# A change to a kernel

A Trainium2 kernel in raw Bass. Each change is traced through the code before it is run; then its result is given, and at the end why.

## The inputs

From the reference program:

~~~python
kernel_name = 'mk_vit_tower_postln_d1_tok_img256_r4_0890c2'
~~~

The reference program's inputs, by name, type and shape:

~~~text
x: float32 [128, 64, 64, 64]
L0_tok_ln_q_w: float32 [64]
L0_tok_ln_q_b: float32 [64]
L0_tok_Wq: float32 [64, 64]
L0_tok_ln_kv_w: float32 [64]
L0_tok_ln_kv_b: float32 [64]
L0_tok_Wkv: float32 [128, 64]
L0_tok_proj_w: float32 [64, 64]
L0_tok_proj_b: float32 [64]
L0_attn_w_qkv: float32 [64, 192]
L0_attn_w_proj: float32 [64, 64]
L0_attn_b_proj: float32 [64]
L0_attn_slopes: float32 [8]
L0_ffn_router_w: float32 [8, 64]
L0_ffn_w1: float32 [8, 64, 64]
L0_ffn_b1: float32 [8, 64]
L0_ffn_w2: float32 [8, 64, 64]
L0_ffn_b2: float32 [8, 64]
~~~

## The kernel

This version passes the check below. Parts that the changes do not touch are left out, as marked.

~~~python
from contextlib import ExitStack
import concourse.bass as bass
from concourse import mybir
ALU = mybir.AluOpType
ACT = mybir.ActivationFunctionType
AX = mybir.AxisListType.X
F32 = mybir.dt.float32
F16 = mybir.dt.float16
I32 = mybir.dt.int32
def vit_tower_kernel(nc, x, ln_q_w, ln_q_b, Wq, ln_kv_w, ln_kv_b, Wkv, proj_w, proj_b,
                     w_qkv, w_proj, b_proj, slopes, router_w, w1, b1, w2, b2, out):
    P = 128
    B, C, HH, WW = x.shape
    ST = 4
    N = ST * ST
    PX = HH * WW // 2
    HEADS = slopes.shape[0]
    D = C // HEADS
    E = router_w.shape[0]
    SL = 2 * HEADS
    UNITS = B
    TOK_SCALE = float(C) ** -0.5
    ATT_SCALE = float(D) ** -0.5
    EPS = 1e-5
# ... lines 25 to 29 left out
    def done(i, s, lag, per, plus=0):
# ... lines 31 to 35 left out
    def pairs(i, back, per=1):
# ... lines 37 to 39 left out
    def floor0(n):
        return max(0, n) if isinstance(n, int) else n
    def chain(eng, sem, base):
        n = [0]
        def link(ins):
            n[0] += 1
            ins.then_inc(sem, 1)
            eng.wait_ge(sem, base + n[0])
        return link, n
# ... lines 49 to 59 left out
    with ExitStack() as ctx:
        def sb(name, shape, dt=F32):
            return ctx.enter_context(nc.sbuf_tensor(name, shape, dt))
        def sem(name):
            return ctx.enter_context(nc.semaphore(name))
        ps = ctx.enter_context(nc.psum_tensor("ps", [P, 8, 512], F32))
# ... lines 66 to 71 left out
        ident = sb("ident", [P, P])
        centre2 = sb("centre2", [P, P])
# ... lines 74 to 92 left out
        h1 = sb("h1", [P, UNITS, P])
        with ExitStack() as early:
            def sb1(name, shape, dt=F32):
                return early.enter_context(nc.sbuf_tensor(name, shape, dt))
# ... lines 97 to 211 left out
            def _(sp):
                sp.wait_ge(s_zero, 8)
                todo = [
# ... lines 215 to 231 left out
                for dst, src in todo:
                    sp.dma_start(dst, src).then_inc(ld_w, 16)
                assert len(todo) == LOADS
                def load(i, s):
                    sp.wait_ge(lo_done, done(i, s, 1, 2))
                    for b in range(ST):
                        sp.dma_start(xb[:, b * PX // ST:(b + 1) * PX // ST].rearrange("p (a w) -> p a w", w=WW),
                                     xr[bass.ds(i * P, P), s, :, b, :]).then_inc(x_in[s], 16)
# ... lines 240 to 245 left out
            def _(pe):
# ... lines 247 to 252 left out
                nc.tensor.transpose(ps[:, 1, 2 * P:3 * P], qd_tok[:], ident[:]).then_inc(s_pe0, 1)
                pe.wait_ge(s_dve0, 2)
                def step(i, s):
# ... lines 256 to 258 left out
                    def two_pixels(j):
# ... lines 260 to 270 left out
                        for n in (2 * j, 2 * j + 1):
# ... lines 272 to 279 left out
                            mm = nc.tensor.matmul(cv, l, w_h[:, 0:2 * P], start=False, stop=True)
                        mm.then_inc(grp, 1)
# ... lines 282 to 309 left out
                    def attend(r):
# ... lines 311 to 316 left out
                        for j in range(4 * r, 4 * r + 4):
                            mm = nc.tensor.matmul(B7[:, 0:P], vpad[:, s, j * P:(j + 1) * P],
                                                  sm[:, j * P:(j + 1) * P], start=(j == 0),
                                                  stop=(j == SL - 1 and s == 0))
                        if r == 3:
                            if s == 1:
                                pe.wait_ge(sb_done, pairs(i, -1))
                                pe.wait_ge(qd_done, pairs(i, -1))
                                mm = nc.tensor.matmul(B7[:, 0:P], sblk[:], qdm[:], start=False, stop=True)
                            mm.then_inc(o_done, 1)
                    def aggregated():
                        if there(i, s, 2):
# ... lines 329 to 333 left out
                            nc.tensor.transpose(B6[:, 0:P], aggn[:], ident[:]).then_inc(agT_pe, 1)
# ... lines 335 to 374 left out
            def _(act):
# ... lines 376 to 381 left out
                def step(i, s):
# ... lines 383 to 385 left out
                    def pixels_values(j):
# ... lines 387 to 393 left out
                        for n in range(2):
                            for m in range(2):
                                k = 4 * j + 2 * n + m
                                ins = squares(cvw[:, n, m * C:(m + 1) * C], ssq[:, s, k:k + 1])
                        ins.then_inc(cv_done, 1)
                        nc.scalar.activation(vs[:, s, 2 * j * P:(2 * j + 2) * P].rearrange("p (n c) -> p n c", c=P),
                                             cvw[:, :, P:2 * P], ACT.Copy).then_inc(cv_done, 1)
                    def high(half):
                        if there(i, s, -1):
                            act.wait_ge(x_in[o], 16 * ST * (i + 1 if s == 0 else i + 2))
                            act.wait_ge(grp, done(i, s, 1, NS))
                            at = slice(half * PX // 2, (half + 1) * PX // 2)
                            nc.scalar.activation(xh[:, o, at], xb[:, at], ACT.Copy).then_inc(hi_done, 1)
# ... lines 407 to 409 left out
                    if there(i, s, 3):
# ... lines 411 to 414 left out
                        nc.scalar.activation(qT[:, o, :], B6[:, 0:P], ACT.Copy, scale=ATT_SCALE).then_inc(qk_ev, 1)
                        nc.scalar.activation(kT[:, o, :], B6[:, P:2 * P], ACT.Copy).then_inc(qk_ev, 1)
                    if there(i, s, 5):
                        act.wait_ge(lt_done, done(i, s, 5, 1))
                        for m in range(2):
                            ins = squares(lt[:, m * C:(m + 1) * C], ssq[:, o, 2 * N + m:2 * N + m + 1],
                                          l2[:, m * C:(m + 1) * C])
                        ins.then_inc(ln_sq, 1)
                    pixels_values(1)
                    if there(i, s, 3):
                        act.wait_ge(vk_pe, done(i, s, 3, 1))
                        act.wait_ge(lt_done, done(i, s, 5, 1))
                        nc.scalar.activation(
                            vpad[:, o, :].rearrange("p (j w) -> p j w", w=VW)[:, :, 0:D],
                            B6[:, 0:P].rearrange("p (j d) -> p j d", d=D), ACT.Copy).then_inc(vk_ev, 1)
                        if s == 1:
                            act.wait_ge(s_pe, pairs(i, -1))
                            act.wait_ge(kd_done, pairs(i, -1))
                            nc.scalar.activation(vpl[:], B6[:, 0:P], ACT.Copy).then_inc(st_ev, 1)
                            nc.scalar.activation(kpl[:], B6[:, P:2 * P], ACT.Copy).then_inc(st_ev, 1)
                        nc.scalar.activation(htok[:, o, :], B6[:, 2 * P:3 * P], ACT.Copy).then_inc(vk_ev, 1)
                    pixels_values(2)
                    if there(i, s, -1):
# ... lines 438 to 440 left out
                        for m in range(2):
                            ins = squares(B6[:, P + m * C:P + (m + 1) * C],
                                          ssq[:, o, 2 * N + 2 + m:2 * N + 3 + m])
                        ins.then_inc(qp_ev, 1)
                        nc.scalar.activation(h1[:, bass.ds(2 * i + s + 1, 1), :], red[:].unsqueeze(1),
                                             ACT.Copy, scale=1.0 / N).then_inc(rcp_done, 1)
# ... lines 447 to 458 left out
                    if there(i, s, 4):
                        act.wait_ge(o_done, done(i, s, 4, 1))
                        act.wait_ge(pr_done, done(i, s, 5, 1))
                        nc.scalar.activation(oT[:], B7[:, 0:P], ACT.Copy).then_inc(oT_done, 1)
# ... lines 463 to 465 left out
            def _(pool):
# ... lines 467 to 482 left out
                def step(i, s):
                    o = 1 - s
                    if there(i, s, -1):
                        link, n = chain(pool, xs_ch, done(i, s, 0, 3))
                        pool.wait_ge(x_in[o], 16 * ST * (i + 1 if s == 0 else i + 2))
                        pool.wait_ge(xs_done, done(i, s, 0, 1))
                        link(nc.gpsimd.tensor_tensor(xt[:], xb[:, 0:PX // 2], xb[:, PX // 2:PX], ALU.add))
                        link(nc.gpsimd.tensor_tensor(xt[:, 0:PX // 4], xt[:, 0:PX // 4], xt[:, PX // 4:PX // 2],
                                                     ALU.add))
                        xp = xt[:, 0:PX // 4].rearrange("p (k d) -> p d k", d=ST)
                        link(nc.gpsimd.tensor_tensor(xp[:, 0:2, :], xp[:, 0:2, :], xp[:, 2:4, :], ALU.add))
                        pool.wait_ge(qp_pe, done(i, s, 0, 1))
                        pool.wait_ge(rcp_done, done(i, s, 0, 1))
                        nc.gpsimd.tensor_tensor(red[:], xp[:, 0, :], xp[:, 1, :], ALU.add).then_inc(xs_done, 1)
                        pool.wait_ge(hi_done, done(i, s, -1, 2))
                        at = slice(PX // 2, PX)
                        nc.gpsimd.tensor_tensor(xl[:, o, at], xb[:, at], xh[:, o, at],
                                                ALU.subtract).then_inc(lo_done, 1)
                    if there(i, s, 3):
                        pool.wait_ge(qk_ev, done(i, s, 3, 2))
                        pool.wait_ge(sc_done, done(i, s, 5, 4))
                        nc.gpsimd.tensor_tensor(
                            qm[:, o, :].rearrange("p (j c) -> p j c", c=P),
                            qT[:, o, :].unsqueeze(1).to_broadcast([P, SL, P]),
                            headmask[:].unsqueeze(2).to_broadcast([P, SL, P]), ALU.mult).then_inc(qm_done, 1)
                        pool.wait_ge(vk_ev, done(i, s, 3, 2))
                        nc.gpsimd.tensor_tensor(htok[:, o, :], htok[:, o, :], bp_row[:],
                                                ALU.add).then_inc(hb_done, 1)
                    if there(i, s, 1):
                        pool.wait_ge(aw_done, done(i, s, 1, 1))
                        pool.wait_ge(agg_done, done(i, s, 2, 1))
                        nc.gpsimd.tensor_tensor(
                            pv[:].rearrange("p (k d) -> p k d", d=D),
                            vs[:, o, :].rearrange("p (k d) -> p k d", d=D),
                            aw[:].unsqueeze(2).to_broadcast([P, N * SL, D]), ALU.mult).then_inc(pv_done, 1)
                units(pool, step)
            @block.vector
            def _(dve):
# ... lines 521 to 556 left out
                V.tensor_scalar(centre2[:], w_ckv[:, 0:P], 2.0, None, ALU.mult).then_inc(s_dve0, 1)
                dve.wait_ge(s_pe0, 1)
                for j, dst in ((0, w_qc[:, 0:P]), (1, w_ckv[:, 2 * P:3 * P]), (2, w_ckv[:, P:2 * P]), (3, w_pj[:])):
                    link(V.tensor_tensor(dst, ps[:, 0, j * P:(j + 1) * P], blockmask[:], ALU.mult))
                link(V.tensor_scalar(w_qc[:, 0:P], w_qc[:, 0:P], 1.0 / N, None, ALU.mult))
                link(V.tensor_copy(bq_row[:], ps[:, 1, 0:P]))
                link(V.tensor_scalar(bk_row[:], ps[:, 1, P:2 * P], WS, None, ALU.mult))
                link(V.tensor_scalar(w_ckv[:, P:3 * P], w_ckv[:, P:3 * P], WS, None, ALU.mult))
                link(V.tensor_copy(w_h[:], w_ckv[:]))
                link(V.tensor_tensor(w_l[:], w_ckv[:], w_h[:], ALU.subtract))
                link(V.tensor_copy(qdec[:], ps[:, 1, 2 * P:3 * P]))
                V.tensor_tensor(decay[:], decay[:], tril[:].unsqueeze(1).to_broadcast([P, HEADS, P]),
                                ALU.mult).then_inc(s_dve0, 1)
                dve.wait_ge(s_dve0, 2)
                def heads(ap):
                    return ap.rearrange("p (m c) -> p m c", c=C)
                def step(i, s):
                    o = 1 - s
                    def keys(g):
                        if there(i, s, 0):
                            dve.wait_ge(grp, done(i, s, 1, NS, 2 * g + 2))
                            V.tensor_tensor(kq[:, g * GN * P:(g + 1) * GN * P].rearrange("p (n c) -> p n c", c=P),
                                            KB[g % 2].rearrange("p (n c) -> p n c", c=P),
                                            qq[:, s, :].unsqueeze(1).to_broadcast([P, GN, P]),
# ... lines 581 to 592 left out
                    if there(i, s, 1):
                        dve.wait_ge(kq_done, done(i, s, 1, NG))
                        V.tensor_reduce(sc[:], kq[:].rearrange("p (k d) -> p k d", d=D), AX,
                                        ALU.add).then_inc(dred_done, 1)
                    mask(0)
                    if there(i, s, 2):
                        dve.wait_ge(pv_done, done(i, s, 2, 1))
                        V.tensor_reduce(agg[:], pv[:].rearrange("p (n c) -> p c n", c=P), AX,
                                        ALU.add).then_inc(agg_ch, 1)
                    mask(1)
                    if there(i, s, -1):
                        dve.wait_ge(hi_done, done(i, s, -1, 2, -1))
                        at = slice(0, PX // 2)
                        V.tensor_tensor(xl[:, o, at], xb[:, at], xh[:, o, at],
                                        ALU.subtract).then_inc(lo_done, 1)
                    if there(i, s, 2):
                        dve.wait_ge(agg_ch, done(i, s, 2, 1))
                        dve.wait_ge(agT_pe, done(i, s, 3, 1))
                        V.tensor_tensor(aggn[:].rearrange("p (j d) -> p j d", d=D),
                                        agg[:].rearrange("p (j d) -> p j d", d=D),
                                        rden[:].unsqueeze(2).to_broadcast([P, SL, D]), ALU.mult).then_inc(agg_done, 1)
# ... lines 614 to 616 left out
                    link, n = chain(dve, newt_ch, (2 * i + s + 1) * 9)
# ... lines 618 to 620 left out
                    link(V.tensor_scalar(var[:], ssq[:, o, :], 64.0 / 9.0 / C, 64.0 / 9.0 * EPS, ALU.mult, ALU.add))
                    link(V.tensor_scalar(yrs[:].bitcast(I32), var[:].bitcast(I32), -0.5, float(0x5f3759df),
                                         ALU.mult, ALU.add))
                    link(V.tensor_tensor(yt[:], yrs[:], yrs[:], ALU.mult))
                    link(V.tensor_tensor(yt[:], yt[:], var[:], ALU.mult))
                    link(V.scalar_tensor_tensor(yt[:], yt[:], -10.0 / 3.0, yt[:], ALU.add, ALU.mult))
                    link(V.scalar_tensor_tensor(yrs[:], yt[:], 5.0, yrs[:], ALU.add, ALU.mult))
                    link(V.scalar_tensor_tensor(yt[:], yrs[:], -9.0 / 128.0, yrs[:], ALU.mult, ALU.mult))
                    link(V.tensor_tensor(yt[:], yt[:], var[:], ALU.mult))
                    link(V.scalar_tensor_tensor(yrs[:], yt[:], 1.5, yrs[:], ALU.add, ALU.mult))
                    assert n[0] == 9
                    rs_b = yrs[:, 0:2 * N].unsqueeze(2).to_broadcast([P, 2 * N, HEADS])
                    link_q, nq = chain(dve, q_ch, done(i, s, 0, 3))
                    link, n = chain(dve, soft_ch, done(i, s, 2, 5))
                    if there(i, s, 1):
# ... lines 636 to 640 left out
                        link(V.tensor_tensor(sn, sn, sbias[:, o, :].unsqueeze(1).to_broadcast([P, N, SL]), ALU.add))
                        link(V.tensor_reduce(mx[:], sc[:].rearrange("p (n j) -> p j n", j=SL), AX, ALU.max))
                        V.tensor_tensor(sn, sn, mx[:].unsqueeze(1).to_broadcast([P, N, SL]),
                                        ALU.subtract).then_inc(s3_done, 1)
# ... lines 645 to 647 left out
                    if there(i, s, 3) and s == 1:
                        dve.wait_ge(st_ev, pairs(i, 0, 2))
                        dve.wait_ge(s_pe, pairs(i, -1))
                        V.tensor_tensor(kd[:].rearrange("p (m h d) -> p m h d", m=2, d=D),
                                        kpl[:].rearrange("p (m h d) -> p m h d", m=2, d=D),
                                        kdec[:].unsqueeze(1).unsqueeze(3).to_broadcast([P, 2, HEADS, D]),
                                        ALU.mult).then_inc(kd_done, 1)
                    if there(i, s, 5):
                        V.tensor_tensor(h1[:, bass.ds(2 * i + s - 5, 1), :].rearrange("p u (m c) -> p (u m) c", c=C),
                                        heads(lt[:]), yrs[:, 2 * N:2 * N + 2].unsqueeze(2).to_broadcast([P, 2, C]),
                                        ALU.mult).then_inc(h1_done, 1)
                    if there(i, s, -1):
                        link_q(V.tensor_tensor(heads(q2[:]), heads(qps[:]),
                                               yrs[:, 2 * N + 2:2 * N + 4].unsqueeze(2).to_broadcast([P, 2, C]),
                                               ALU.mult))
                    if there(i, s, 1):
# ... lines 664 to 667 left out
                        link(V.tensor_reduce(den[:], ex[:].rearrange("p (n j) -> p j n", j=SL), AX, ALU.add))
                    if there(i, s, -1):
                        link_q(V.tensor_tensor(qq[:, o, :], q2[:], bq_row[:], ALU.add))
                        link_q(V.tensor_tensor(qc[:], qq[:, o, :], bk_row[:], ALU.mult))
                        assert nq[0] == 3
                        V.tensor_reduce(sbias[:, o, :], qc[:].rearrange("p (j d) -> p j d", d=D), AX,
                                        ALU.add).then_inc(qp_done, 1)
                    if there(i, s, 1):
                        link(V.reciprocal(rden[:], den[:]))
                        assert n[0] == 5
                    if there(i, s, 2):
                        dve.wait_ge(pj_done, done(i, s, 2, 1))
                        dve.wait_ge(vk_pe, done(i, s, 4, 1))
                        dve.wait_ge(rcp_done, done(i, s, 2, 1))
                        V.scalar_tensor_tensor(hT[:, s, :].unsqueeze(1), B6[:, P:2 * P].unsqueeze(1), pb_col[:, 0:1],
                                               h1[:, bass.ds(2 * i + s - 2, 1), :],
                                               ALU.add, ALU.add).then_inc(hT_done, 1)
                    keys(2)
                    keys(3)
                    if there(i, s, 4) and s == 0:
                        dve.wait_ge(s_pe, pairs(i, -1))
                        dve.wait_ge(o_done, done(i, s, 5, 1))
                        V.tensor_tensor(sblk[:].rearrange("p (j d) -> p j d", d=D),
                                        B6[:, 3 * P:4 * P].rearrange("p (j d) -> p j d", d=D),
                                        headmask[:].unsqueeze(2).to_broadcast([P, SL, D]),
                                        ALU.mult).then_inc(sb_done, 1)
                    if there(i, s, 4):
                        dve.wait_ge(pr_done, done(i, s, 4, 1))
                        dve.wait_ge(h1_done, done(i, s, 5, 1))
                        dve.wait_ge(hb_done, done(i, s, 4, 1))
# ... lines 698 to 727 stand in the diff
            st_a = sem("st_a")
            tr_a = sem("tr_a")
            tv_a = sem("tv_a")
            lg_pe = sem("lg_pe")
            lg_done = sem("lg_done")
            rt_ch = sem("rt_ch")
            rt_sub = sem("rt_sub")
# ... lines 735 to 755 stand in the diff
                for i in (0, 1):
                    step(i, 0)
                    step(i, 1)
                with eng.Fori(2, G // 2 - 1) as i:
                    step(i, 0)
                    step(i, 1)
                step(G // 2 - 1, 0)
# ... lines 763 to 787 stand in the diff
                    sp.wait_ge(y_done, gdone(i, s, 0, 1))
                    for a in range(2):
                        for c in range(2):
                            k = 2 * a + c
                            sp.dma_start(out[bass.ds(i * 8 + 4 * s + 2 * a, 2), c * P:(c + 1) * P, :].rearrange(
                                "m p d -> p m d"), outb[:, s, k * P:(k + 1) * P].rearrange(
                                "p (m d) -> p m d", m=2)).then_inc(out_done[s], 16)
                with sp.Fori(0, G // 2) as i:
                    store(i, 0)
# ... lines 797 to 802 stand in the diff
                def logits(i, s):
                    o = 1 - s
                    if gthere(i, s, 0):
                        pe.wait_ge(st_a, gdone(i, s, 0, 1))
                        pe.wait_ge(tv_a, gdone(i, s, 2, 1))
                        for k in range(4):
                            mm = nc.tensor.transpose(ps[:, s, k * P:(k + 1) * P], st[:, s, k * P:(k + 1) * P],
                                                     ident[:])
                        mm.then_inc(tr_a, 1)
                    if gthere(i, s, 1):
                        pe.wait_ge(tv_a, gdone(i, s, 1, 1))
                        pe.wait_ge(lg_done, gdone(i, s, 3, 1))
                        for k in range(4):
                            mm = nc.tensor.matmul(ps[:, 2 + o, k * 2 * E:(k + 1) * 2 * E],
# ... lines 817 to 865 stand in the diff
                        act.wait_ge(tr_a, gdone(i, s, 1, 1))
                        nc.scalar.activation(st[:, o, :].rearrange("p (k c) -> p k c", c=P),
                                             h1[:, bass.ds(i * 8 + 4 * s + 4, 4), :], ACT.Copy).then_inc(st_a, 1)
                    if gthere(i, s, 0):
                        act.wait_ge(tr_a, gdone(i, s, 0, 1))
                        act.wait_ge(lg_pe, gdone(i, s, 2, 1))
                        nc.scalar.activation(tokT[:, s, :], ps[:, s, :], ACT.Copy).then_inc(tv_a, 1)
                    if gthere(i, s, 1):
                        act.wait_ge(lg_pe, gdone(i, s, 1, 1))
                        nc.scalar.activation(lg[:, bass.ds(i * 16 + 8 * s - 8, 8), :],
                                             ps[:, 2 + o, 0:8 * E].rearrange("p (t e) -> p t e", e=E),
                                             ACT.Copy).then_inc(lg_done, 1)
                nc.scalar.activation(st[:, 0, :].rearrange("p (k c) -> p k c", c=P), h1[:, 0:4, :],
                                     ACT.Copy).then_inc(st_a, 1)
# ... lines 880 to 922 stand in the diff
                rank_b = rank[:].unsqueeze(1).to_broadcast([P, T, E])
                link(V.tensor_reduce(r1[:], lg[:], AX, ALU.max))
                V.tensor_tensor(lg[:], lg[:], over_e(r1[:]), ALU.subtract).then_inc(rt_sub, 1)
                dve.wait_ge(rt_exp, 1)
                link(V.tensor_reduce(r1[:], lg[:], AX, ALU.add))
                link(V.reciprocal(r2[:], r1[:]))
                link(V.tensor_tensor(lg[:], lg[:], over_e(r2[:]), ALU.mult))
                def first_largest(src, hot):
                    link(V.tensor_reduce(r1[:], src, AX, ALU.max))
                    link(V.tensor_tensor(hot, src, over_e(r1[:]), ALU.is_equal))
                    link(V.tensor_tensor(hot, hot, rank_b, ALU.mult))
                    link(V.tensor_reduce(r2[:], hot, AX, ALU.max))
                    link(V.tensor_tensor(hot, hot, over_e(r2[:]), ALU.is_equal))
                first_largest(lg[:], ra[:])
                link(V.scalar_tensor_tensor(comb[:], ra[:], -2.0, lg[:], ALU.mult, ALU.add))
                first_largest(comb[:], rb[:])
                link(V.tensor_tensor(ra[:], ra[:], rb[:], ALU.add))
                link(V.tensor_tensor(lg[:], lg[:], ra[:], ALU.mult))
# ... lines 941 to 993 stand in the diff
        'L0_ffn_router_w', 'L0_ffn_w1', 'L0_ffn_b1', 'L0_ffn_w2', 'L0_ffn_b2']
_OUTS = [((128, 256, 64), 'float32')]
def kernel(**inputs):
    import numpy as _np
    import concourse.bacc as _bacc
    from concourse import mybir as _mybir
    from concourse.bass_utils import run_bass_kernel_spmd as _run
    nc = _bacc.Bacc("TRN2", target_bir_lowering=False, num_devices=1)
    arrays, args = {}, []
    for name in _INS:
        a = _np.ascontiguousarray(inputs[name])
        arrays[f"in_{name}_dram"] = a
        args.append(nc.dram_tensor(f"in_{name}_dram", a.shape, _mybir.dt.from_np(a.dtype), kind="ExternalInput").ap())
    for i, (shape, dtype) in enumerate(_OUTS):
        dt = _mybir.dt.from_np(_np.dtype(dtype))
        args.append(nc.dram_tensor(f"out_{i}_dram", shape, dt, kind="ExternalOutput").ap())
# ... lines 1010 to 1012 left out
~~~

## The check

Each version is built for the chip and then run in the instruction-level simulator with its race detector on. The run must end, and the outputs must be finite and agree with the reference within bounds. A version can fail by a data race, a semaphore race, a deadlock, NaN or inf, wrong values, a read of memory that it has not written, or a refusal by the build. The simulator fills memory that was never written with NaN and refuses most reads of bytes that still belong to an earlier tile. The race detector takes semaphore waits and drains, with what follows from them, as order. Queue order serves between TensorE's matmuls and transposes, except in the row-tile case below; on another engine it does not order a compute instruction's write after an earlier compute instruction's read, whatever the distance. It also counts as data races, when nothing orders them, two engines on one PSUM bank and 32-partition quadrant, reads included; two matmuls from different row tiles of one tiling mode into one bank and quadrant; and two Pool instructions in which different Q7 cores both read or both write the same 16 partitions, the cores being counted from each operand's start partition. A wait on an engine's compute instruction covers its earlier compute instructions. Most reads of SBUF or PSUM bytes last written under another tensor's name are refused, padding included.

## Change 1, to the kernel above

~~~diff
--- before.py
+++ after.py
@@ -698,30 +698,37 @@
                         V.tensor_tensor(lt[:], B7[:, P:2 * P], htok[:, s, :], ALU.add).then_inc(lt_done, 1)
                 units(dve, step)
         G = UNITS // 4
+        NP = E // 2
         with ExitStack() as late:
             def sb2(name, shape, dt=F32):
                 return late.enter_context(nc.sbuf_tensor(name, shape, dt))
-            w1bd = sb2("w1bd", [P, E, P])
-            w2bd = sb2("w2bd", [P, E, P])
+            w1p = sb2("w1p", [P, NP, P])
+            w2p = sb2("w2p", [P, NP, C])
             rt = sb2("rt", [P, 2 * E])
-            b1c = sb2("b1c", [P, E])
+            b1p = sb2("b1p", [P, NP])
             b2v = sb2("b2v", [P, 4, P])
+            b2h = sb2("b2h", [P, 4, P], F16)
+            b2l = sb2("b2l", [P, 4, P], F16)
+            selj = sb2("selj", [P, 8 * E])
+            sel = sb2("sel", [P, 8 * E, C], F16)
+            ident16 = sb2("ident16", [P, P], F16)
             lg = sb2("lg", [P, 2 * UNITS, E])
             ra = sb2("ra", [P, 2 * UNITS, E])
             rb = sb2("rb", [P, 2 * UNITS, E])
             comb = sb2("comb", [P, 2 * UNITS, E])
+            cmb = sb2("cmb", [P, G, 2, 8 * E], F16)
             r1 = sb2("r1", [P, 2 * UNITS])
             r2 = sb2("r2", [P, 2 * UNITS])
             rank = sb2("rank", [P, E])
             st = sb2("st", [P, 2, 4 * P])
             tokT = sb2("tokT", [P, 2, 4 * P])
-            cb = sb2("cb", [P, 2, P])
-            cbT = sb2("cbT", [P, 2, P])
-            hid = sb2("hid", [P, 2, E, 4 * P])
-            pr = sb2("pr", [P, E, P])
-            y = sb2("y", [P, 4 * P])
+            cbT = sb2("cbT", [P, 2, P], F16)
+            hid = sb2("hid", [P, 4, 2, 4 * P])
+            yT = sb2("yT", [P, 4 * P])
+            y = sb2("y", [P, 2, 4 * P])
             y2 = sb2("y2", [P, 4 * P])
-            nst = sb2("nst", [P, 8, 8])
+            nst = sb2("nst", [P, 4, 8])
+            yrs2 = sb2("yrs2", [P, 2, 8])
             outb = sb2("outb", [P, 2, 4 * P])
             ld2 = sem("ld2")
             z2 = sem("z2")
@@ -735,21 +742,30 @@
             rt_exp = sem("rt_exp")
             comb_done = sem("comb_done")
             st_b = sem("st_b")
-            tr_b = sem("tr_b")
-            tv_b = sem("tv_b")
+            tr_t = sem("tr_t")
+            ev_t = sem("ev_t")
+            tr_c = sem("tr_c")
+            ev_c = sem("ev_c")
             up_done = sem("up_done")
             gelu_done = sem("gelu_done")
+            bc_done = sem("bc_done")
+            hc_done = sem("hc_done")
             dn_done = sem("dn_done")
-            x0_done = sem("x0_done")
-            pr_read = sem("pr_read")
-            x0_read = sem("x0_read")
+            ev_yt = sem("ev_yt")
+            tr_y = sem("tr_y")
+            ev_y = sem("ev_y")
+            sq_done = sem("sq_done")
             y_ch = sem("y_ch")
             y_done = sem("y_done")
             out_done = [sem("out_done0"), sem("out_done1")]
-            def gdone(i, s, lag, per):
+            UB = [ps[:, 0:2, :], ps[:, 2:4, :]]
+            BB = [ps[:, 4, :], ps[:, 5, :]]
+            YB = ps[:, 6, :]
+            TB = ps[:, 7, :]
+            def gdone(i, s, lag, per, plus=0):
                 if isinstance(i, int):
-                    return max(0, min(G, 2 * i + s - lag + 1)) * per
-                return i * (2 * per) + (s - lag + 1) * per
+                    return max(0, max(0, min(G, 2 * i + s - lag + 1)) * per + plus)
+                return i * (2 * per) + (s - lag + 1) * per + plus
             def gthere(i, s, lag):
                 return not isinstance(i, int) or 0 <= 2 * i + s - lag < G
             def groups(eng, step):
@@ -763,25 +779,51 @@
                 step(G // 2 - 1, 1)
                 step(G // 2, 0)
             block2 = late.enter_context(nc.Block())
-            LOADS2 = 16
+            LOADS2 = 8 + 4 * NP + 16
             @block2.gpsimd
             def _(pool):
-                for t in (w1bd, w2bd, rt, b2v, cb):
+                for t in (rt, b2v):
                     nc.gpsimd.memset(t[:], 0.0).then_inc(z2, 1)
                 for e in range(E):
                     nc.gpsimd.memset(rank[:, e:e + 1], float(E - e)).then_inc(z2, 1)
+                def stage(i, s):
+                    pool.wait_ge(tr_t, gdone(i, s, 2, 1))
+                    nc.gpsimd.tensor_copy(st[:, s, :].rearrange("p (k c) -> p k c", c=P),
+                                          h1[:, bass.ds(i * 8 + 4 * s, 4), :]).then_inc(st_b, 1)
+                def step(i, s):
+                    o = 1 - s
+                    if gthere(i, s, -2):
+                        stage(i + 1, s)
+                    if gthere(i, s, 1):
+                        pool.wait_ge(ev_y, gdone(i, s, 1, 1))
+                        pool.wait_ge(y_ch, gdone(i, s, 2, 10, -9))
+                        nc.gpsimd.tensor_tensor(y2[:], y[:, o, :], y[:, o, :], ALU.mult).then_inc(sq_done, 1)
+                        pool.wait_ge(y_ch, gdone(i, s, 1, 10))
+                        pool.wait_ge(out_done[o], 64 * (i - 1 if s == 0 else i))
+                        nc.gpsimd.tensor_tensor(
+                            outb[:, o, :].rearrange("p (t c) -> p t c", c=C),
+                            y[:, o, :].rearrange("p (t c) -> p t c", c=C),
+                            yrs2[:, o, :].unsqueeze(2).to_broadcast([P, 8, C]), ALU.mult).then_inc(y_done, 1)
+                pool.wait_ge(lg_done, G)
+                stage(0, 0)
+                stage(0, 1)
+                groups(pool, step)
             @block2.sync
             def _(sp):
-                sp.wait_ge(z2, 5 + E)
+                sp.wait_ge(z2, 2 + E)
                 todo = []
                 for m in range(2):
                     r = slice(64 * m, 64 * m + 64)
-                    todo += [(w1bd[r, :, r], w1.rearrange("e i o -> i e o")),
-                             (w2bd[r, :, r], w2.rearrange("e i o -> i e o")),
-                             (rt[r, m * E:(m + 1) * E], router_w.rearrange("e c -> c e")),
-                             (b1c[r, :], b1.rearrange("e c -> c e"))]
-                    todo += [(b2v[k * 2 * E + m * E:k * 2 * E + (m + 1) * E, k, r], b2) for k in range(4)]
-                assert len(todo) == LOADS2
+                    for p in range(NP):
+                        todo += [(w1p[r, p, 0:C], w1[2 * p, :, :]), (w1p[r, p, C:P], w1[2 * p + 1, :, :])]
+                        todo += [(w2p[r, p, :], w2[2 * p + m, :, :]),
+                                 (b1p[r, p:p + 1], b1[2 * p + m, :].unsqueeze(1))]
+                    todo += [(rt[r, m * E:(m + 1) * E], router_w.rearrange("e c -> c e"))]
+                    for hl in range(2):
+                        for k in range(4):
+                            at = hl * 64 + k * 2 * E + m * E
+                            todo += [(b2v[at:at + E, k, r], b2)]
+                assert len(todo) == 2 * (4 * NP + 1 + 8)
                 for dst, src in todo:
                     sp.dma_start(dst, src, allow_slow_non_contiguous=True).then_inc(ld2, 16)
                 def store(i, s):
@@ -797,6 +839,7 @@
                     store(i, 1)
                 for s in range(2):
                     sp.wait_ge(out_done[s], G // 2 * 64)
+            LOADS2 = 2 * (4 * NP + 1 + 8)
             @block2.tensor
             def _(pe):
                 pe.wait_ge(ld2, 16 * LOADS2)
@@ -817,49 +860,95 @@
                                                   tokT[:, o, k * P:(k + 1) * P], rt[:], start=True, stop=True)
                         mm.then_inc(lg_pe, 1)
                 groups(pe, logits)
-                def turn(i, s):
-                    pe.wait_ge(st_b, gdone(i, s, 0, 2))
-                    pe.wait_ge(tv_b, gdone(i, s, 1, 2))
+                def turn_tokens(i, s):
+                    pe.wait_ge(st_b, gdone(i, s, 0, 1))
+                    pe.wait_ge(ev_c, gdone(i, s, 1, 1))
+                    pe.wait_ge(ev_y, gdone(i, s, 3, 1))
                     for k in range(4):
-                        nc.tensor.transpose(ps[:, 0, k * P:(k + 1) * P], st[:, s, k * P:(k + 1) * P], ident[:])
-                    nc.tensor.transpose(ps[:, 1, 0:P], cb[:, s, :], ident[:]).then_inc(tr_b, 1)
+                        mm = nc.tensor.transpose(TB[:, k * P:(k + 1) * P], st[:, s, k * P:(k + 1) * P], ident[:])
+                    mm.then_inc(tr_t, 1)
+                def turn_weights(i, s):
+                    pe.wait_ge(ev_t, gdone(i, s, 0, 1))
+                    nc.tensor.matmul(TB[:, 0:P], cmb[:, bass.ds(2 * i + s, 1), :, :].rearrange(
+                        "p g h j -> p (g h j)"), ident16[:], start=True, stop=True).then_inc(tr_c, 1)
+                def up(i, s, p):
+                    pe.wait_ge(gelu_done, gdone(i, s, 0, NP, p - NP - 1))
+                    if p == 0:
+                        pe.wait_ge(ev_t, gdone(i, s, 0, 1))
+                    for m in range(2):
+                        r = slice(64 * m, 64 * m + 64)
+                        mm = nc.tensor.matmul(UB[p % 2][:, m, :], w1p[r, p, :], tokT[r, s, :], start=True, stop=True)
+                    mm.then_inc(up_done, 1)
+                def spread(i, s, p):
+                    if p == 0:
+                        pe.wait_ge(ev_c, gdone(i, s, 0, 1))
+                    for m in range(2):
+                        pe.wait_ge(hc_done, gdone(i, s, 0, 2 * NP, 2 * p + m - 2 * NP - 1))
+                        for k in range(4):
+                            j = k * 2 * E + m * E + 2 * p
+                            mm = nc.tensor.matmul(BB[m][:, k * P:(k + 1) * P],
+                                                  sel[:, j:j + 2, :].rearrange("p j c -> p (j c)"),
+                                                  cbT[:, s, :], start=True, stop=True)
+                        mm.then_inc(bc_done, 1)
+                def own(i, s):
+                    pe.wait_ge(ev_yt, gdone(i, s, 1, 1))
+                    nc.tensor.matmul(YB, centre2[:], tokT[:, s, :], start=True, stop=False, skip_group_check=True)
+                    for t in (b2h, b2l):
+                        for k in range(4):
+                            nc.tensor.matmul(YB[:, k * P:(k + 1) * P], t[:, k, :], cbT[:, s, :], start=False,
+                                             stop=False, skip_group_check=True)
+                def down(i, s, p):
+                    pe.wait_ge(hc_done, gdone(i, s, 0, 2 * NP, 2 * p + 2 - 2 * NP))
+                    for m in range(2):
+                        r = slice(64 * m, 64 * m + 64)
+                        mm = nc.tensor.matmul(YB[r, :], w2p[:, p, :], hid[:, p, m, :], start=False,
+                                              stop=(p == NP - 1), skip_group_check=True)
+                    mm.then_inc(dn_done, 1)
+                def turn_back(i, s):
+                    pe.wait_ge(ev_c, gdone(i, s, 0, 1, 2) if not isinstance(i, int) else min(G, 2 * i + s + 3))
+                    pe.wait_ge(ev_yt, gdone(i, s, 0, 1))
+                    for k in range(4):
+                        mm = nc.tensor.transpose(TB[:, k * P:(k + 1) * P], yT[:, k * P:(k + 1) * P], ident[:])
+                    mm.then_inc(tr_y, 1)
                 def step(i, s):
-                    o = 1 - s
-                    if isinstance(i, int) and i == 0 and s == 0:
-                        turn(i, s)
-                    for e in range(E):
-                        if e == E - 1 and gthere(i, s, -1):
-                            if s == 0:
-                                turn(i, 1)
-                            else:
-                                turn(i + 1, 0)
-                        if gthere(i, s, 0):
-                            if e == 0:
-                                pe.wait_ge(tv_b, gdone(i, s, 0, 2))
-                            pe.wait_ge(gelu_done, floor0(gdone(i, s, 1, E) + e - 1))
-                            nc.tensor.matmul(ps[:, 2 + e % 2, :], w1bd[:, e, :], tokT[:, s, :], start=True,
-                                             stop=True).then_inc(up_done, 1)
-                        if gthere(i, s, 1):
-                            k, f = e // 2, e % 2
-                            if e == 0:
-                                pe.wait_ge(gelu_done, gdone(i, s, 1, E))
-                            pe.wait_ge(pr_read, floor0(gdone(i, s, 2, 8) + e - 1))
-                            for q in range(4):
-                                mm = nc.tensor.matmul(ps[:, 4 + f, q * P:(q + 1) * P],
-                                                      hid[:, o, 4 * f + q, k * P:(k + 1) * P],
-                                                      w2bd[:, 4 * f + q, :], start=True, stop=True)
-                            mm.then_inc(dn_done, 1)
-                            if f == 1:
-                                pe.wait_ge(x0_read, floor0(gdone(i, s, 2, 4) + k - 1))
-                                nc.tensor.matmul(ps[:, 6 + k % 2, 0:P], cbT[:, o, :], b2v[:, k, :],
-                                                 start=True, stop=False)
-                                nc.tensor.matmul(ps[:, 6 + k % 2, 0:P], tokT[:, o, k * P:(k + 1) * P], centre2[:],
-                                                 start=False, stop=True).then_inc(x0_done, 1)
-                pe.wait_ge(rt_ch, 6)
+                    after = (i, 1) if s == 0 else (i + 1, 0)
+                    before = (i - 1, 1) if s == 0 else (i, 0)
+                    here, prev, more = gthere(i, s, 0), gthere(i, s, 1), gthere(i, s, -1)
+                    if here:
+                        up(i, s, 1)
+                    if more:
+                        turn_tokens(*after)
+                    if here:
+                        spread(i, s, 0)
+                    if prev:
+                        down(*before, NP - 1)
+                    if here:
+                        up(i, s, 2)
+                    if more:
+                        turn_weights(*after)
+                    if here:
+                        spread(i, s, 1)
+                        own(i, s)
+                        down(i, s, 0)
+                        up(i, s, 3)
+                        spread(i, s, 2)
+                    if prev:
+                        turn_back(*before)
+                    if here:
+                        down(i, s, 1)
+                    if more:
+                        up(*after, 0)
+                    if here:
+                        spread(i, s, 3)
+                        down(i, s, 2)
+                pe.wait_ge(rt_ch, 13)
+                pe.wait_ge(comb_done, 2)
+                turn_tokens(0, 0)
+                turn_weights(0, 0)
+                up(0, 0, 0)
                 groups(pe, step)
             @block2.scalar
             def _(act):
-                act.wait_ge(z2, 5 + E)
                 def logits(i, s):
                     o = 1 - s
                     if gthere(i, s, -1):
@@ -880,43 +969,67 @@
                 groups(act, logits)
                 act.wait_ge(rt_sub, 1)
                 nc.scalar.activation(lg[:], lg[:], ACT.Exp).then_inc(rt_exp, 1)
-                def stage(i, s):
-                    act.wait_ge(tr_b, gdone(i, s, 2, 1))
-                    nc.scalar.activation(st[:, s, :].rearrange("p (k c) -> p k c", c=P),
-                                         h1[:, bass.ds(i * 8 + 4 * s, 4), :], ACT.Copy).then_inc(st_b, 1)
-                    nc.scalar.activation(cb[:, s, 0:8 * E].rearrange("p (t e) -> p t e", e=E),
-                                         comb[:, bass.ds(i * 16 + 8 * s, 8), :], ACT.Copy).then_inc(st_b, 1)
-                act.wait_ge(comb_done, 1)
-                stage(0, 0)
+                def tokens(i, s):
+                    act.wait_ge(tr_t, gdone(i, s, 0, 1))
+                    nc.scalar.activation(tokT[:, s, :], TB, ACT.Copy).then_inc(ev_t, 1)
+                def weights(i, s):
+                    act.wait_ge(tr_c, gdone(i, s, 0, 1))
+                    nc.scalar.activation(cbT[:, s, :], TB[:, 0:P], ACT.Copy).then_inc(ev_c, 1)
+                def gelu(i, s, p):
+                    act.wait_ge(up_done, gdone(i, s, 0, NP, p + 1 - NP))
+                    act.wait_ge(dn_done, gdone(i, s, 1, NP, p + 1 - NP))
+                    nc.scalar.activation(hid[:, p, :, :], UB[p % 2], ACT.Gelu,
+                                         bias=b1p[:, p:p + 1]).then_inc(gelu_done, 1)
+                def summed(i, s):
+                    act.wait_ge(dn_done, gdone(i, s, 0, NP))
+                    act.wait_ge(tr_y, gdone(i, s, 1, 1))
+                    nc.scalar.activation(yT[:], YB, ACT.Copy).then_inc(ev_yt, 1)
+                def turned(i, s):
+                    act.wait_ge(tr_y, gdone(i, s, 0, 1))
+                    act.wait_ge(y_done, gdone(i, s, 2, 1))
+                    nc.scalar.activation(y[:, s, :], TB, ACT.Copy).then_inc(ev_y, 1)
                 def step(i, s):
-                    if gthere(i, s, 0):
-                        act.wait_ge(tr_b, gdone(i, s, 0, 1))
-                        act.wait_ge(x0_done, gdone(i, s, 2, 4))
-                        nc.scalar.activation(tokT[:, s, :], ps[:, 0, :], ACT.Copy).then_inc(tv_b, 1)
-                        nc.scalar.activation(cbT[:, s, :], ps[:, 1, 0:P], ACT.Copy).then_inc(tv_b, 1)
-                        act.wait_ge(dn_done, gdone(i, s, 2, 8))
-                        for e in range(E):
-                            if e == E // 2 and gthere(i, s, -1):
-                                if s == 0:
-                                    stage(i, 1)
-                                else:
-                                    stage(i + 1, 0)
-                            act.wait_ge(up_done, floor0(gdone(i, s, 0, E) - E + 1 + e))
-                            nc.scalar.activation(hid[:, s, e, :], ps[:, 2 + e % 2, :], ACT.Gelu,
-                                                 bias=b1c[:, e:e + 1]).then_inc(gelu_done, 1)
+                    after = (i, 1) if s == 0 else (i + 1, 0)
+                    before = (i - 1, 1) if s == 0 else (i, 0)
+                    here, prev, more = gthere(i, s, 0), gthere(i, s, 1), gthere(i, s, -1)
+                    if here:
+                        gelu(i, s, 1)
+                    if more:
+                        tokens(*after)
+                    if prev:
+                        summed(*before)
+                    if here:
+                        gelu(i, s, 2)
+                    if more:
+                        weights(*after)
+                    if here:
+                        gelu(i, s, 3)
+                    if prev:
+                        turned(*before)
+                    if more:
+                        gelu(*after, 0)
+                tokens(0, 0)
+                weights(0, 0)
+                gelu(0, 0, 0)
                 groups(act, step)
             @block2.vector
             def _(dve):
                 V = nc.vector
-                dve.wait_ge(z2, 5 + E)
+                dve.wait_ge(z2, 2 + E)
                 dve.wait_ge(ld2, 16 * LOADS2)
                 T = 2 * UNITS
                 link, n = chain(dve, rt_ch, 0)
-                for t, w in ((w2bd, 2 * E), (b2v, 2 * 4)):
+                for t, w in ((w2p, NP), (b2v, 2 * 4)):
                     th = t[:].rearrange("p e (m c) -> p (e m) c", c=C)
                     link(V.tensor_reduce(r1[:, 0:w], th, AX, ALU.add))
                     link(V.tensor_scalar(r2[:, 0:w], r1[:, 0:w], -1.0 / C, None, ALU.mult))
                     link(V.tensor_tensor(th, th, r2[:, 0:w].unsqueeze(2).to_broadcast([P, w, C]), ALU.add))
+                link(V.memset(r1[:], 0.0))
+                link(V.tensor_copy(b2h[:], b2v[:]))
+                link(V.tensor_tensor(b2l[:], b2v[:], b2h[:], ALU.subtract))
+                link(V.tensor_tensor(selj[:], ident[:, 0:8 * E], ident[:, 8 * E:16 * E], ALU.add))
+                link(V.tensor_copy(ident16[:], ident[:]))
+                link(V.tensor_copy(sel[:], selj[:].unsqueeze(2).to_broadcast([P, 8 * E, C])))
                 dve.wait_ge(lg_done, G)
                 def over_e(ap):
                     return ap.unsqueeze(2).to_broadcast([P, T, E])
@@ -941,53 +1054,43 @@
                 link(V.tensor_reduce(r1[:], lg[:], AX, ALU.add))
                 link(V.tensor_scalar(r1[:], r1[:], 1e-12, None, ALU.max))
                 link(V.reciprocal(r2[:], r1[:]))
-                V.tensor_tensor(comb[:], lg[:], over_e(r2[:]), ALU.mult).then_inc(comb_done, 1)
-                def per_token(ap):
-                    return ap.rearrange("p (t c) -> p t c", c=C)
+                link(V.tensor_tensor(comb[:], lg[:], over_e(r2[:]), ALU.mult))
+                cg = comb[:].rearrange("p (g t) e -> p g (t e)", t=8)
+                V.tensor_copy(cmb[:, :, 0, :], cg).then_inc(comb_done, 1)
+                dve.wait_ge(comb_done, 1)
+                V.tensor_tensor(cmb[:, :, 1, :], cg, cmb[:, :, 0, :], ALU.subtract).then_inc(comb_done, 1)
+                def weighted(i, s, p):
+                    for m in range(2):
+                        if m == 0:
+                            dve.wait_ge(gelu_done, gdone(i, s, 0, NP, p + 1 - NP))
+                        dve.wait_ge(bc_done, gdone(i, s, 0, 2 * NP, 2 * p + m + 1 - 2 * NP))
+                        V.tensor_tensor(hid[:, p, m, :], BB[m], hid[:, p, m, :], ALU.mult).then_inc(hc_done, 1)
                 def step(i, s):
                     o = 1 - s
-                    if not gthere(i, s, 1):
-                        return
-                    YCH = 4 + 2 + 9
-                    link, n = chain(dve, y_ch, gdone(i, s, 2, YCH))
-                    if isinstance(i, int) and i == 0:
-                        dve.wait_ge(comb_done, 1)
-                    for k in range(4):
-                        for f in range(2):
-                            j = 2 * k + f
-                            dve.wait_ge(dn_done, floor0(gdone(i, s, 1, 8) - 7 + j))
-                            wv = comb[:, bass.ds(i * 16 + 8 * s - 8 + 2 * k, 2), 4 * f:4 * f + 4].rearrange(
-                                "p m e -> p e m")
-                            ins = V.tensor_tensor(
-                                pr[:, 4 * f:4 * f + 4, :].rearrange("p e (m c) -> p e m c", c=C),
-                                ps[:, 4 + f, :].rearrange("p (e m c) -> p e m c", e=4, c=C),
-                                wv.unsqueeze(3).to_broadcast([P, 4, 2, C]), ALU.mult)
-                            ins.then_inc(pr_read, 1)
-                        dve.wait_ge(pr_read, floor0(gdone(i, s, 1, 8) - 6 + 2 * k))
-                        link(V.tensor_reduce(y[:, k * P:(k + 1) * P], pr[:].rearrange("p e c -> p c e"), AX, ALU.add))
-                        dve.wait_ge(x0_done, floor0(gdone(i, s, 1, 4) - 3 + k))
-                        ins = V.tensor_tensor(y[:, k * P:(k + 1) * P], ps[:, 6 + k % 2, 0:P],
-                                              y[:, k * P:(k + 1) * P], ALU.add)
-                        ins.then_inc(x0_read, 1)
-                        dve.wait_ge(x0_read, floor0(gdone(i, s, 1, 4) - 3 + k))
-                    v, t, yy = nst[:, 2, :], nst[:, 3, :], nst[:, 4, :]
-                    link(V.tensor_tensor(y2[:], y[:], y[:], ALU.mult))
-                    link(V.tensor_reduce(nst[:, 0, :], per_token(y2[:]), AX, ALU.add))
-                    link(V.tensor_scalar(v, nst[:, 0, :], 64.0 / 9.0 / C, 64.0 / 9.0 * EPS, ALU.mult, ALU.add))
-                    link(V.tensor_scalar(yy.bitcast(I32), v.bitcast(I32), -0.5, float(0x5f3759df), ALU.mult, ALU.add))
-                    link(V.tensor_tensor(t, yy, yy, ALU.mult))
-                    link(V.tensor_tensor(t, t, v, ALU.mult))
-                    link(V.scalar_tensor_tensor(t, t, -10.0 / 3.0, t, ALU.add, ALU.mult))
-                    link(V.scalar_tensor_tensor(yy, t, 5.0, yy, ALU.add, ALU.mult))
-                    link(V.scalar_tensor_tensor(t, yy, -9.0 / 128.0, yy, ALU.mult, ALU.mult))
-                    link(V.tensor_tensor(t, t, v, ALU.mult))
-                    link(V.scalar_tensor_tensor(yy, t, 1.5, yy, ALU.add, ALU.mult))
-                    assert n[0] == YCH, n
-                    dve.wait_ge(out_done[o], 64 * out_before(i, s))
-                    V.tensor_tensor(per_token(outb[:, o, :]), per_token(y[:]),
-                                    yy.unsqueeze(2).to_broadcast([P, 8, C]), ALU.mult).then_inc(y_done, 1)
-                def out_before(i, s):
-                    return i - 1 if s == 0 else i
+                    if gthere(i, s, 0):
+                        weighted(i, s, 0)
+                        weighted(i, s, 1)
+                        weighted(i, s, 2)
+                    if gthere(i, s, 1):
+                        YCH = 10
+                        link, n = chain(dve, y_ch, gdone(i, s, 2, YCH))
+                        dve.wait_ge(sq_done, gdone(i, s, 1, 1))
+                        dve.wait_ge(y_done, gdone(i, s, 3, 1))
+                        a, v, t, yy = nst[:, 0, :], nst[:, 1, :], nst[:, 2, :], yrs2[:, o, :]
+                        link(V.tensor_reduce(a, y2[:].rearrange("p (t c) -> p t c", c=C), AX, ALU.add))
+                        link(V.tensor_scalar(v, a, 64.0 / 9.0 / C, 64.0 / 9.0 * EPS, ALU.mult, ALU.add))
+                        link(V.tensor_scalar(yy.bitcast(I32), v.bitcast(I32), -0.5, float(0x5f3759df), ALU.mult,
+                                             ALU.add))
+                        link(V.tensor_tensor(t, yy, yy, ALU.mult))
+                        link(V.tensor_tensor(t, t, v, ALU.mult))
+                        link(V.scalar_tensor_tensor(t, t, -10.0 / 3.0, t, ALU.add, ALU.mult))
+                        link(V.scalar_tensor_tensor(yy, t, 5.0, yy, ALU.add, ALU.mult))
+                        link(V.scalar_tensor_tensor(t, yy, -9.0 / 128.0, yy, ALU.mult, ALU.mult))
+                        link(V.tensor_tensor(t, t, v, ALU.mult))
+                        link(V.scalar_tensor_tensor(yy, t, 1.5, yy, ALU.add, ALU.mult))
+                        assert n[0] == YCH, n
+                    if gthere(i, s, 0):
+                        weighted(i, s, 3)
                 groups(dve, step)
 _INS = ['x', 'L0_tok_ln_q_w', 'L0_tok_ln_q_b', 'L0_tok_Wq', 'L0_tok_ln_kv_w', 'L0_tok_ln_kv_b', 'L0_tok_Wkv',
         'L0_tok_proj_w', 'L0_tok_proj_b', 'L0_attn_w_qkv', 'L0_attn_w_proj', 'L0_attn_b_proj', 'L0_attn_slopes',
~~~

### Trace

1. Hunks in order.
   - Allocations: bd weights give way to w1p/w2p/b1p. New: b2h, b2l, selj, sel, ident16, cmb, yT, yrs2. hid becomes [P,4,2,512], y gets two slots. UB is banks 0-3, BB 4-5, YB 6, TB 7.
   - Semaphores replaced; gdone gains `plus`.
   - Pool: memsets of rt and b2v, stage, squares, final scaling. Sync: new load list.
   - `LOADS2` rebound. PE: new helpers and order. ACT: the z2 wait goes; tokens, weights, gelu, summed, turned.
   - DVE: six more links, cmb in two halves, weighted, a 10-link norm chain.

2. Sizes and loads. The output gives B=128, so UNITS=128 and G=32. `8 * E` filling half of 128 gives E=8, NP=4. The todo list per m is 16+1+8=25, so 50 in all. The first `LOADS2` is 40, but it is rebound to `2 * (4 * NP + 1 + 8)` = 50 before PE and DVE use it. Both wait for 800, the full total. z2 receives 2+8=10, and `2 + E` is 10. w1p, w2p and b1p are covered fully by DMAs; rt and b2v are zeroed first. The highest b2v row is 64+48+8+8=128, in range.

3. Does ACT lose order with its z2 wait? It reads b1p only in gelu, behind `up_done`, and PE waited on ld2 first. That closes it.

4. rt_ch. The loop gives 6; memset, b2h, b2l, selj, ident16 and sel make 12. PE waits for 13. Too high? The 13th link is `tensor_reduce(r1[:], lg[:]...)`, after `lg_done, G`, which PE's finished logits allow. It is reached, and comb_done 2 is later still on DVE.

5. Space: hid drops from 32768 to 16384 bytes; sel and cmb add 8192 each; the bd weights shrink from 8192 to 3072 and pr's 4096 goes. The late total falls slightly, so nothing grows.

6. Values. w1p on each partition half holds experts 2p and 2p+1 as columns, so up with K=64 puts expert 2p on partitions 0-63 and 2p+1 on 64-127. b1p matches. cmb column order is h, then t*8+e, with t=2k+m. The matmul with ident16 turns it to rows. selj row r has a one at j=r or j=r-64, so spread adds the high and low halves at `j = k * 2 * E + m * E + 2 * p`. w2p rows carry the same two experts. b2 stands in rows for both halves, and b2h+b2l restores it. own is the former product transposed. The centring of w2p (4 groups) and b2v (8 groups) is kept.

7. Accumulation in bank 6. own begins with start=True over 128 partitions and 512 columns, setting every bit; all later products use start=False. down writes `YB[r, :]` at 0 or 64 with M=64, K=128, so column tiles differ and the row tile does not. Could a second start wipe it? The starts of spread, up and TB lie in banks 4-5, 0-3 and 7. In spread, four starts in one bank accumulate nothing; the Trainium skill's PSUM page says that clearing bits leaves data.

8. Row tiles. up m=0 (rows 0-63) goes to bank 0 or 2, m=1 to bank 1 or 3. Each bank sees one row tile only; the full-row logits writes are separated by lg_done and comb_done. No bank sharing results.

9. Bank 7. PE order at step g is tokens(g+1), weights(g+1), turn_back(g-1). Tokens(g+1) waits ev_c = g+1 and ev_y = g-1, which covers turn_back(g-2), the last user. Weights waits ev_t g+2. turn_back(q=g-1) needs ev_c q+3 = g+2. At g=31 the integer branch gives min(32,33)=32, reachable; at g=29 in the loop it is 31. All three evacuations are on ACT.

10. UB and hid. up(g,p) waits 4g+p-1 gelus, including index 4g+p-2 in the same pair. gelu(g,p) waits up_done 4g+p+1 and dn_done 4(g-1)+p+1, so hid slot p is free of down(g-1,p), which itself waited for the DVE products. ACT's gelu reads two banks while PE fills the other pair.

11. BB. spread waits hc 8g+2p+m-1, which covers index 8g+2p+m-2, the same bank. weighted waits bc 8g+2p+m+1 and gelu_done 4g+p+1. down waits hc 8g+2p+2. One PSUM input per DVE operation, legal.

12. tokT and cbT: the slot is rewritten after tr_t or tr_c, issued behind up(g-2,3), spread(g-2,3) and own(g-2). PE completes matmuls in order, per the skill's TensorE page. The reuse is ordered.

13. st: stage(g) waits tr_t g-1, covering turn_tokens(g-2). The first Pool write waits lg_done 32, covering both ACT's writes and PE's reads. yT: summed waits tr_y q. y: turned waits y_done q-1, the release of q-2.

14. y2: Pool waits (g-1)*10-9; at g=4 that is 21, the reduction of group 2, when squaring group 3. At g=1 it floors to 0. yrs2: DVE waits y_done g-2, releasing group g-3 of the same slot. The chain has ten links from base (g-1)*10, and Pool waits g*10. outb waits 64*(i-1) or 64*i, the earlier stores of that slot. Pool touches SBUF only, each core its own partitions.

15. Deadlock, middle trip g=4.
   - up1 needs gelu_done 16: gelu(3,3). spread0 needs hc 31 and 32, i.e. weighted(3,3), which stands behind chain(2).
   - chain(2) needs turned(2), and that needs turn_back(2), in PE step 3. No loop back.
   - up2 needs 17, gelu(4,0), issued in ACT step 3. own needs summed(3), after down(3,3), already issued.
   - up3 needs gelu1; spread2 needs weighted(4,1); turn_back(3) needs weights(5), behind gelu2, whose up is issued. down1 needs 36, up(5,0) needs 19, spread3 needs weighted(4,2), all prior.
   - weighted(4,3) follows chain(3), which needs turned(3) behind gelu3, fed by up3.
   The order advances.

16. Ends. Startup: PE turns tokens and weights 0 and up(0,0,0); ACT mirrors this; Pool stages 0 and 1. At g=31 `more` is false. At (16,0) only down(31,3), turn_back(31), summed, turned and the norm run; ev_c 32 is met. stage in the loop reaches group 31, the peeled trips none. groups peels i=0 and 1, so symbolic counts never go negative.

17. Preparation: each b2h, b2l, selj and sel read is chained. comb is linked before cmb, and the low half waits comb_done 1. Reductions write fp32. `skip_group_check` does not appear in the printed old kernel, so its acceptance rests on the builder.

18. Forecast: no fault found. The riskiest access is bank 7 with three producers; `pe.wait_ge(ev_c, ... min(G, 2 * i + s + 3))` with the ev_y and ev_t waits closes it. Residual risk lies in the builder and in the fp16 splits. A pass is expected.

Verdict before the run: it passes the check (chance of passing: 83 in 100).

### Result

The version passed the check. It also gave the right result on a Trainium2 chip.

## Why change 1 passed

A near version failed with a data race:

~~~text
PsumBankConflict: PSUM bank conflict (core 0): Activation READ(ps) and the earlier PE WRITE(ps) both use PSUM bank 7, partitions 0-31, and nothing orders them: the earlier instruction is PE instruction #16148 and engine Activation is only synchronized with PE instructions through #16140.
Prior Instruction I-5602 :  PE Matmult out=[dt.float32@ps_set+3968:[[4096, 128], [1, 128]]] in=[dt.float32@ident_set:[[128, 128], [1, 128]], dt.float32@st_set+896:[[1024, 128], [1, 128]]] start_tensor_calc=True stop_tensor_calc=True is_transpose=True tile_size=(128, 128) tile_position=(0, 0)  update:S[tr_t]++1
[cut]
~~~

From that version to this one:

~~~diff
--- before.py
+++ after.py
@@ -863,4 +863,5 @@
                 def turn_tokens(i, s):
                     pe.wait_ge(st_b, gdone(i, s, 0, 1))
+                    pe.wait_ge(ev_c, gdone(i, s, 1, 1))
                     pe.wait_ge(ev_y, gdone(i, s, 3, 1))
                     for k in range(4):
~~~

The tightest place is PSUM bank 7, `TB`, at start-up. PE issues `turn_weights(0, 0)`, `up(0, 0, 0)`, then `up(0, 0, 1)` and `turn_tokens(0, 1)`. ACT's `weights(0, 0)` must read `TB` before those transposes overwrite it. `pe.wait_ge(ev_c, gdone(i, s, 1, 1))` asks for 1 there and orders the two.

Without it nothing does: `ev_y` and the `gelu_done` waits of both `up` calls come to 0, `st_b` is Pool's, and no `turn_back` is issued yet. For g of 1 or more, `up(g, 1)` waits for 4g gelus. Gelu number 4g follows `weights(g)` on ACT, so that read is covered anyway.

The near version lacks exactly this line. Its message names the PE write: bank 7 at offset 3968 (7 × 512 + 384), from `st` at 896 (slot 1, k = 3), updating `tr_t`. That fits `turn_tokens(0, 1)`. The ACT read is likely `weights(0, 0)`: #16140 to #16148 is eight, matching two `up` calls of two matmuls each plus four transposes, if #16140 is `turn_weights(0, 0)`.

The deciding rule, stated by the check and the Trainium skill's PSUM page, is that two engines may not meet unordered on one bank and quadrant.

The trace in hindsight. The forecast was right. Step 9 decided it: "Tokens(g+1) waits ev_c = g+1" is correct. Step 18 rightly calls bank 7 the riskiest access, but the `ev_c` wait that it quotes is the one in `turn_back`. Its claim that this wait closes the bank with the `ev_y` and `ev_t` waits is false: the near version had all three and failed for want of the `ev_c` wait in `turn_tokens`. The trace did not work out that the `turn_tokens` wait matters only at g = 0, where it is 1 and nothing else orders the read; step 15 ran only g = 4, and step 16 listed the start-up calls without their waits.

Another false phrase, step 16: "the peeled trips none". The peeled trips i = 0 and 1 do stage, groups 2 to 5; only those from i = 15 stage none. The other counts recompute as written. The pass settles step 17's doubt about `skip_group_check` in the builder and step 18's about the fp16 splits for these inputs. Step 17 left builder acceptance open rather than guess.

To carry over. When several producers share one PSUM bank in a software pipeline, trace the first trip as well as a middle one: check that each write waits for the previous reader's evacuation where the other waits still floor to 0 and the later stages are not yet issued.
